# A change to a kernel

A Trainium2 kernel in Tile for eight cores. Each change is traced through the code before it is run; then its result is given, and at the end why.

## The inputs

From the reference program:

~~~python
kernel_name = 'mk_sandwich_d1_jaxref_r8_60c4e7'
~~~

The reference program's inputs, by name, type and shape, before any split over the cores:

~~~text
L0_attn_x: bfloat16 [2, 1024, 128]
L0_attn_Wq: bfloat16 [128, 1024]
L0_attn_Wk: bfloat16 [128, 1024]
L0_attn_Wv: bfloat16 [128, 1024]
L0_attn_Wo: bfloat16 [1024, 128]
L0_attn_bo: bfloat16 [128]
L0_attn_rel_pos_bias: bfloat16 [16, 128]
L0_ffn_Wfc_s: bfloat16 [128, 512]
L0_ffn_bfc_s: bfloat16 [512]
L0_ffn_Wproj_s: bfloat16 [512, 128]
L0_ffn_bproj_s: bfloat16 [128]
L0_ffn_Wr: bfloat16 [128, 8]
L0_ffn_Wfc: bfloat16 [8, 128, 512]
L0_ffn_bfc: bfloat16 [8, 512]
L0_ffn_Wproj: bfloat16 [8, 512, 128]
L0_ffn_bproj: bfloat16 [8, 128]
~~~

## The kernel

This version passes the check below.

~~~python
import functools
import numpy as np
import concourse.bass as bass
from concourse import mybir
from concourse.bass_isa import ReduceOp
ACT = mybir.ActivationFunctionType
ALU = mybir.AluOpType
F32, F16, BF16, U32, I32, U8 = mybir.dt.float32, mybir.dt.float16, mybir.dt.bfloat16, mybir.dt.uint32, mybir.dt.int32, mybir.dt.uint8
CORES = ("core_a", "core_b", "hbm")
GROUPS = [list(range(8))]
EPS = 1e-5
TRACE_MAX = 730.0
TRACE_PER_BIAS = 1200.0 / 64
def input_shard_spec():
    return {
        "L0_attn_Wq": (None, CORES),
        "L0_attn_Wk": (None, CORES),
        "L0_attn_Wv": (None, CORES),
        "L0_attn_rel_pos_bias": (CORES, None),
    }
def segments(par):
    def seg(j, off=0):
        c0 = (j + 1 - par) // 2
        return (j, c0, off)
    if par == 0:
        return [[seg(0)], [seg(2), seg(6, 384)], [seg(1), seg(5, 384)], [seg(3), seg(4, 256)]]
    return [[seg(0)], [seg(2), seg(6, 384)], [seg(1)], [seg(3), seg(7, 384)], [seg(4), seg(5, 256)]]
ORDER = [segments(0), segments(1)]
PAIRS = [[0, 1], [2, 3], [4, 5], [6, 8], [7]]
POOL_EM = {(0, 0), (0, 1), (1, 0), (1, 1), (1, 2)}
ACT_EV = {("q", 2)}
SPLIT_EV = set()
BRANCH = ("ex", 0, 0, 1)
LAST, HALVES = (1, 1, 4), [slice(0, 1), slice(1, 2)]
POOL_PP = (4, 5, 6, 8, 7)
SLOTS = {"S": 2, "m": 4}
FILL = 0.8
MM = 0.000513
def av_parts(par, b):
    k = len(ORDER[par])
    if (par, b) == (1, 1):
        return [((0, 1), 0, 4), ((2, 3), 0, 3), ((2, 3), 3, 4), ((2, 3), 4, 5)]
    return [((0, 1), 0, k), ((2,), 0, k), ((3,), 0, k)]
def graph():
    g = {}
    def add(key, eng, dur, deps, alloc=None, uses=(), row=False):
        g[key] = (eng, dur, list(deps), alloc, list(uses), row)
    for key, t in (("QK0", 8.15), ("xT0", 7.0), ("xTa", 9.55), ("E", 8.0), ("Wo", 17.5), ("Wf0", 13.0), ("Wf1", 16.0), ("Wp", 21.5)):
        add((key,), "X", t, [])
    add(("pj", "v", 0), "PE", 0.28, [("xT0",)], "m")
    add(("ev", "v", 0), "DVE", 0.6, [("pj", "v", 0)], None, [("pj", "v", 0)])
    for n, gr in [("k", 1), ("q", 2), ("k", 2), ("v", 1), ("k", 3), ("q", 1), ("v", 2), ("v", 3), ("q", 3)]:
        add(("pj", n, gr), "PE", 0.28, [("xTa",)], "m")
        act = (n, gr) in ACT_EV
        if (n, gr) in SPLIT_EV:
            add(("eh", n, gr), "ACT", 0.265, [("pj", n, gr)], None, [("pj", n, gr)])
            add(("ev", n, gr), "DVE", 0.331, [("pj", n, gr)], None, [("pj", n, gr)])
            continue
        add(("ev", n, gr), "ACT" if act else "DVE", 0.48 if act else 0.6, [("pj", n, gr)], None, [("pj", n, gr)])
    src = lambda n, gr: ([("QK0",)] if gr == 0 else [("ev", n, gr)]) + ([("eh", n, gr)] if (n, gr) in SPLIT_EV else [])
    prev = None
    for par in range(2):
        for b in range(2):
            for bi, bank in enumerate(ORDER[par]):
                js = [j for (j, _, _) in bank]
                deps = [d for j in js for d in src("k", 2 * b + j % 2)] + src("q", 2 * b + par) + ([prev] if prev else [])
                cols = sum((4 - c0) * 128 for (_, c0, _) in bank)
                q, e, m = ("qk", par, b, bi), ("ex", par, b, bi), ("em", par, b, bi)
                add(q, "PE", cols * MM, deps, "S", (), True)
                add(e, "ACT", 0.955 if (par, b, bi) == LAST else 0.905, [q], None, [q])
                single = len(bank) == 1
                pool = (par, bi) in POOL_EM
                add(m, "Pool" if pool else "DVE", (0.625 if single else 1.105) if pool else (0.21 if (par, b, bi) == LAST else 0.335),
                    [e, ("E",)])
                prev = q
            first = {}
            for k, (cs, b0, b1) in enumerate(av_parts(par, b)):
                need, cnt, vg = [], 0, set()
                for bi in range(b0, b1):
                    for (j, _, _) in ORDER[par][bi]:
                        c = sum(j <= 2 * c_ + par for c_ in cs)
                        if c:
                            cnt += 2 * c
                            need.append(("em", par, b, bi))
                            vg.add(("ev", "v", 2 * b + j % 2))
                a = ("av", par, b, k)
                cp = cs[0] // 2
                if cp not in first:
                    first[cp] = [a]
                    add(a, "PE", cnt * 0.034, need + list(vg), "m")
                else:
                    add(a, "PE", cnt * 0.034, need + list(vg) + [first[cp][-1]], None, [first[cp][0]])
                    first[cp].append(a)
            for cp in range(2):
                add(("nr", par, b, cp), "DVE", 0.56, [first[cp][-1]], None, [first[cp][0]])
                add(("ot", par, b, cp), "PE", 0.14, [("nr", par, b, cp)], "m")
                add(("oc", par, b, cp), "DVE", 0.335, [("ot", par, b, cp)], None, [("ot", par, b, cp)])
        add(("sd", par), "Pool", 0.12, [("oc", par, b, cp) for b in range(2) for cp in range(2)])
        add(("ld", par), "X", 2.2, [("sd", par)])
    for e in range(10):
        pool = e in POOL_PP
        dur = 0.1 if e == 9 else (1.105 if pool else 0.335)
        add(("pp", e), "Pool" if pool else "DVE", dur, [("Wf0" if e in (0, 1, 2, 3) else "Wf1",)])
    last = None
    for u in range(2):
        K = lambda n: (n, u)
        add(K("wo"), "PE", 0.62, [("ld", u), ("Wo",)], "m")
        add(K("s1"), "DVE", 0.62, [K("wo")], None, [K("wo")])
        add(K("p1"), "Pool", 0.505, [K("s1")])
        add(K("cv"), "DVE", 0.26, [K("wo")], None, [K("wo")])
        add(K("v2"), "DVE", 0.265, [K("cv"), K("p1")])
        add(K("p2"), "Pool", 0.505, [K("v2")])
        add(K("xi"), "DVE", 0.33, [K("s1"), K("p1")], None, [K("wo")])
        add(K("xn"), "DVE", 0.2, [K("xi"), K("p2")])
        add(K("x1"), "Pool", 0.55, [K("xi")])
        add(K("tp"), "PE", 0.07, [K("xn")], "m")
        add(K("xT"), "DVE", 0.135, [K("tp")], None, [K("tp")])
        add(K("rm"), "PE", 0.03, [K("xT"), ("pp", 9)], "m")
        add(K("rt"), "DVE", 0.36, [K("rm")], None, [K("rm")])
        add(K("rd"), "Pool", 0.35, [K("rt")])
        add(K("rg"), "ACT", 0.1, [K("rd")])
        add(K("ga"), "Pool", 1.0, [K("rg")])
        add(K("gt"), "PE", 0.07, [K("ga")], "m")
        add(K("gc"), "DVE", 0.135, [K("gt")], None, [K("gt")])
        for pr, es in enumerate(PAIRS):
            n = len(es)
            add(("up", u, pr), "PE", 0.225 * n, [K("xT")] + [("pp", e) for e in es] + ([("up", u, pr - 1)] if pr else []), "S")
            dur = 0.051 + 0.427 * n + (1.28 if u == 0 and pr == 0 else 0)
            deps = [("up", u, pr)] + ([("ex", 1, 1, 4)] if u == 0 else [])
            add(("ge", u, pr), "ACT", dur, deps, None, [("up", u, pr)])
            add(("dn", u, pr), "PE", 0.225 * n + (0.07 if 8 in es else 0), [("ge", u, pr), ("Wp",)] + ([K("gc")] if 8 in es else []), "m")
            add(("ac", u, pr), "DVE", 0.27 * n + (0.33 if pr == 3 else 0), [("dn", u, pr), K("ga")] + ([("ac", u, pr - 1)] if pr else []), None, [("dn", u, pr)])
        add(K("s3"), "DVE", 0.62, [("ac", u, 4)])
        add(K("p3"), "Pool", 0.505, [K("s3")])
        add(K("c3"), "DVE", 0.2, [K("s3")])
        add(K("z"), "DVE", 0.26, [K("c3"), K("p3"), K("x1")])
        add(K("so"), "Pool", 0.12, [K("z")])
        add(K("go"), "X", 2.2, [K("so")])
        add(K("do"), "X", 3.2, [K("go")])
    return g
BONUS = {}
EPS_T = 0.1
LAT = {("DVE", "DVE"): 0.125, ("PE", "PE"): 0.0, ("ACT", "ACT"): 0.0, ("Pool", "Pool"): 0.1}
def bonus(key):
    k = key[0]
    if k in ("av", "nr", "ot", "oc", "em") and key[1] == 0 or k == "sd" and key[1] == 0:
        return BON_A
    if k in ("wo", "s1", "p1", "cv", "v2", "xi", "p2", "xn", "tp", "xT", "rm", "rt", "rg", "ga", "gt", "gc", "up", "ge", "dn", "ac") and key[1] == 0:
        return BON_H
    return 0.0
BON_A, BON_H = 5.0, 0.0
def plan(start):
    g = graph()
    lat = lambda a, b: 0.0 if "X" in (a, b) else LAT.get((a, b), 0.19)
    succ = {k: [] for k in g}
    users = {k: [] for k in g}
    for k, (_, _, deps, _, uses, _) in g.items():
        for d in deps:
            succ[d].append(k)
        for t in uses:
            users[t].append(k)
    prio = {}
    def tail(k):
        if k not in prio:
            prio[k] = g[k][1] + max([tail(s) + lat(g[k][0], g[s][0]) for s in succ[k]], default=0.0)
        return prio[k]
    for k in g:
        tail(k)
    prio = {k: v + bonus(k) for k, v in prio.items()}
    free = dict(start)
    end, beg, order = {}, {}, []
    opened = {"S": [], "m": []}
    rowmode = False
    todo = list(g)
    while todo:
        cand = []
        for k in todo:
            eng, dur, deps, alloc, uses, row = g[k]
            if any(d not in end for d in deps):
                continue
            t = max([end[d] + lat(g[d][0], eng) for d in deps], default=0.0)
            if alloc:
                o = opened[alloc]
                if len(o) >= SLOTS[alloc]:
                    old = o[-SLOTS[alloc]]
                    if any(x not in end for x in users[old]):
                        continue
                    t = max([t] + [end[x] + 0.19 for x in users[old]])
            if eng != "X":
                t = max(t, free[eng])
                if eng == "PE" and row != rowmode:
                    t += 0.1
            cand.append((t, k))
        assert cand, todo
        t0 = min(c[0] for c in cand)
        e0 = {g[k][0] for t, k in cand if t <= t0 + 1e-9}
        pick = max(((prio[k], -t, k) for t, k in cand if g[k][0] in e0 and t <= t0 + (EPS_T if g[k][0] != "X" else 0)), key=lambda z: z[:2])
        k = pick[2]
        t = -pick[1]
        eng, dur, deps, alloc, uses, row = g[k]
        beg[k], end[k] = t, t + dur
        if eng != "X":
            free[eng] = t + dur
        if eng == "PE":
            rowmode = row
        if alloc:
            opened[alloc].append(k)
        order.append(k)
        todo.remove(k)
        if k == BRANCH:
            for e_ in free:
                free[e_] += 0.46
    return order, beg, end, g
START = {"PE": 7.9, "ACT": 8.15, "DVE": 8.52, "Pool": 8.0}
def kernel(tc, ins, outs):
    nc = tc.nc
    x = ins["L0_attn_x"][:, :, :].rearrange("b t d -> (b t) d")
    out = outs[0][:, :, :].rearrange("b t d -> (b t) d")
    cst = np.zeros((128, 136), dtype=np.float16)
    cst[:, 0:128] = np.eye(128)
    cst[:, 128:136] = np.arange(8)
    cst_d = nc.inline_tensor(cst, name="cst_c")
    toep = nc.dram_tensor("toep", [2, 128, 384], F16)
    items = []
    H = {}
    def at(t, fn, *a):
        items.append((t, len(items), fn, a))
    with tc.sbuf_pool(name="sb", bufs=1) as sb, tc.sbuf_pool(name="wk", bufs=6) as wk, \
            tc.psum_pool(name="psS", bufs=2) as psS, tc.psum_pool(name="psM", bufs=4) as psM:
        T = lambda shape, dt, name: sb.tile(shape, dt, name=name)
        X0 = T([128, 4, 128], BF16, "X0")
        xq = T([128, 2, 128], BF16, "xq")
        W = {n: T([128, 128], BF16, "W" + n) for n in "qkv"}
        cs = T([128, 136], F16, "cs")
        eye = cs[:, 0:128]
        iota = T([128, 8], F32, "iota")
        rel = T([2, 128], BF16, "rel")
        Wo = T([128, 8, 128], BF16, "Wo")
        bo = T([1, 128], BF16, "bo")
        Wfr = T([128, 4616], BF16, "Wfr")
        Wfb = T([128, 4616], BF16, "Wfb")
        Wfc = T([128, 4616], F16, "Wfc")
        bpr = T([9, 128], BF16, "bpr")
        Wps = T([128, 4, 128], BF16, "Wps")
        Wpe = T([128, 8, 4, 128], BF16, "Wpe")
        Wf = lambda e: Wfc[:, e * 512:(e + 1) * 512]
        Wp = lambda e: Wps[:, :, :] if e == 8 else Wpe[:, e, :, :]
        ones = T([1, 128], BF16, "ones")
        gf = T([2, 384], F16, "gf")
        nb = T([2, 1], F32, "nb")
        E = T([128, 2, 256], F16, "E")
        dsrc = T([128, 256], F16, "dsrc")
        junk = T([128, 1], F32, "junk")
        QT = [T([128, 4, 128], F16, f"QT{g}") for g in range(4)]
        KT = [T([128, 4, 128], F16, f"KT{g}") for g in range(4)]
        V1 = [T([128, 4, 2, 65], F16, f"V{g}") for g in range(4)]
        xT0 = T([128, 4, 128], F16, "xT0")
        xTo = T([128, 2, 128], F16, "xTo")
        xTa = T([128, 8, 2, 128], F16, "xTa")
        recv = [T([128, 8, 128], F16, f"recv{p}") for p in range(2)]
        send = [T([128, 8, 128], F16, f"send{p}") for p in range(2)]
        gath = [T([64, 8, 2, 128], BF16, f"gath{p}") for p in range(2)]
        osend = [T([128, 128], BF16, f"osend{p}") for p in range(2)]
        Wfc_d, Wfs_d, Wr_d = ins["L0_ffn_Wfc"], ins["L0_ffn_Wfc_s"], ins["L0_ffn_Wr"]
        def wf_part(e0, e1):
            nc.sync.dma_start(out=Wfr[1:128, e0 * 512:e1 * 512].rearrange("p (e h) -> p e h", e=e1 - e0),
                              in_=Wfc_d[e0:e1, 1:128, :].rearrange("e d h -> d e h"))
        def wf_row(e0, e1):
            nc.sync.dma_start(out=Wfb[1:128, e0 * 512:e1 * 512].rearrange("p (e h) -> p e h", e=e1 - e0),
                              in_=Wfc_d[e0:e1, 0:1, :].rearrange("e d h -> d e h").to_broadcast([127, e1 - e0, 512]))
        def loads_a():
            nc.scalar.dma_start(out=X0[:], in_=x[0:1024, :].rearrange("(i q p) d -> q p i d", q=2, p=128)[0])
            pid = nc.sync.partition_id()
            nc.sync.dma_start(out=xq[:], in_=x[bass.ds(pid * 256, 256), :].rearrange("(u p) d -> p u d", p=128))
            nc.scalar.dma_start(out=rel[:], in_=ins["L0_attn_rel_pos_bias"][:, :])
            nc.sync.dma_start(out=W["v"][:], in_=ins["L0_attn_Wv"][:, :])
            nc.scalar.activation(junk[:], dsrc[:, 0:1], ACT.Exp)
            nc.scalar.dma_start(out=W["q"][:], in_=ins["L0_attn_Wq"][:, :])
            nc.scalar.dma_start(out=W["k"][:], in_=ins["L0_attn_Wk"][:, :])
            nc.scalar.dma_start(out=cs[:], in_=cst_d[:, :])
            wf_part(0, 2)
        def hold():
            nc.vector.memset(Wfb[:, 0:1], 0.0)
        def loads_c():
            q = nc.sync
            wf_row(0, 4)
            q.dma_start(out=Wfr[0:1, 0:4096], in_=ins["L0_ffn_bfc"][:, :].rearrange("(o e) h -> o (e h)", o=1))
            q.dma_start(out=Wfr[0:1, 4096:4608], in_=ins["L0_ffn_bfc_s"][:].rearrange("(o h) -> o h", o=1))
            q.dma_start(out=Wfr[1:128, 4608:4616], in_=Wr_d[1:128, :])
            q.dma_start(out=Wfb[1:128, 4608:4616], in_=Wr_d[0:1, :].to_broadcast([127, 8]))
            wf_part(2, 8)
            wf_row(4, 8)
            q.dma_start(out=Wfr[1:128, 4096:4608], in_=Wfs_d[1:128, :])
            q.dma_start(out=Wfb[1:128, 4096:4608], in_=Wfs_d[0:1, :].to_broadcast([127, 512]))
            q.dma_start(out=Wo[:], in_=ins["L0_attn_Wo"][:, :].rearrange("(r p) d -> p r d", p=128))
            q.dma_start(out=bo[:], in_=ins["L0_attn_bo"][:].rearrange("(o d) -> o d", o=1))
            q.dma_start(out=bpr[0:8, :], in_=ins["L0_ffn_bproj"][:, :])
            q.dma_start(out=bpr[8:9, :], in_=ins["L0_ffn_bproj_s"][:].rearrange("(o d) -> o d", o=1))
            q.dma_start(out=Wpe[:], in_=ins["L0_ffn_Wproj"][:, :, :].rearrange("e (p c) d -> p e c d", c=4))
            q.dma_start(out=Wps[:], in_=ins["L0_ffn_Wproj_s"][:, :].rearrange("(p c) d -> p c d", c=4))
        def prep(eng, lo, hi):
            eng.tensor_tensor(Wfc[:, lo:hi], Wfr[:, lo:hi], Wfb[:, lo:hi], ALU.subtract)
        mh = T([128, 8], F32, "mh")
        xn2 = [T([128, 128], F16, f"xn2{u}") for u in range(2)]
        mask = T([128, 256], U8, "mask")
        hind = T([128, 2], F32, "hind")
        chk = T([1, 1], I32, "chk")
        def setup():
            nc.vector.memset(dsrc[:], 0.25)
            nc.gpsimd.memset(gf[:, 0:127], 0.0)
            nc.gpsimd.memset(gf[:, 255:384], 1.0)
            nc.gpsimd.memset(mh[:], -0.5)
            nc.gpsimd.memset(hind[:], 0.0)
            nc.gpsimd.memset(hind[0:64, 0:1], 1.0)
            nc.gpsimd.memset(hind[64:128, 1:2], 1.0)
            for u in range(2):
                nc.gpsimd.memset(xn2[u][:, 0:1], 1.0)
            nc.gpsimd.memset(ones[:], 1.0)
            for g in range(4):
                nc.gpsimd.memset(V1[g][:, :, :, 64:65], 1.0)
            nc.vector.memset(Wfb[0:1], 0.0)
            nc.vector.memset(Wfr[0:1, 4608:4616], 0.0)
        def toeplitz_w():
            nc.vector.tensor_scalar(nb[:], rel[:, 0:1], -1.0 / 64, None, ALU.mult)
            nc.scalar.activation(gf[:, 127:255], rel[:, ::-1], ACT.Exp, bias=nb[:], scale=1.0 / 64)
            nc.sync.dma_start(out=toep[:, :, :], in_=gf[:].unsqueeze(1).to_broadcast([2, 128, 384]))
            tap = bass.AP(tensor=toep, offset=127, ap=[[383, 128], [128 * 384, 2], [1, 256]])
            nc.sync.dma_start(out=E[:, :, :], in_=tap)
        at(0.0, setup)
        at(0.1, loads_a)
        at(2.3, toeplitz_w)
        def dummy(n, cols=256):
            d = psM.tile([128, 512], F32, name="dum", tag="m")
            for _ in range(n):
                nc.tensor.matmul(d[:, 0:cols], dsrc[:, 0:128], dsrc[:, 0:cols], start=True, stop=True)
        st = T([128, 6, 6], F32, "st")
        mv = T([128, 6, 2], F32, "mv")
        ve = T([128, 6], F32, "ve")
        rs = T([128, 6], F32, "rs")
        nm = T([128, 6], F32, "nm")
        xn0 = T([128, 6, 128], F16, "xn0")
        blk = lambda i: X0[:, i, :] if i < 4 else xq[:, i - 4, :]
        def ln1_stats(lo, hi):
            for i in range(lo, hi):
                nc.vector.bn_stats(st[:, i, :], blk(i))
            for i in range(lo, hi):
                nc.vector.bn_aggr(mv[:, i, :], st[:, i, :])
            nc.vector.tensor_scalar(ve[:, lo:hi], mv[:, lo:hi, 1], EPS, None, ALU.add)
            nc.gpsimd.tensor_tensor(rs[:, lo:hi], ve[:, lo:hi], mh[:, lo:hi], ALU.pow)
        xc = T([128, 2, 128], F32, "xc")
        def ln1_nm(lo, hi):
            nc.vector.scalar_tensor_tensor(nm[:, lo:hi], mv[:, lo:hi, 0], -1.0, rs[:, lo:hi], ALU.mult, ALU.mult)
        def ln1_norm(lo, hi, act=False):
            for i in range(lo, hi):
                if act:
                    nc.scalar.activation(xn0[:, i, :], blk(i), ACT.Identity, bias=nm[:, i:i + 1], scale=rs[:, i:i + 1])
                else:
                    nc.vector.tensor_scalar(xn0[:, i, :], blk(i), mv[:, i, 0:1], rs[:, i:i + 1], ALU.subtract, ALU.mult)
        tps = {}
        def ln1_t(lo, hi):
            k = lo // 4
            if k not in tps:
                tps[k] = psM.tile([128, 4, 128], F16, name=f"tp1{k}", tag="m")
            for i in range(lo, hi):
                nc.tensor.transpose(tps[k][:, i - 4 * k, :], xn0[:, i, :], eye)
        def ln1_c(k):
            if k:
                nc.vector.tensor_copy(xTo[:], tps[k][:, 0:2, :])
            else:
                nc.scalar.activation(xT0[:], tps[k][:], ACT.Copy)
        def own():
            nc.vector.tensor_copy(iota[:], cs[:, 128:136])
            for u in range(2):
                nc.vector.tensor_scalar(xc[:, u, :], xq[:, u, :], mv[:, 4 + u, 0:1], None, ALU.subtract)
        gaps = {}
        cur = [None]
        def fill(region):
            n = int(max(0.0, gaps.get(cur[0], 0.0) - 0.25) / 0.131 * FILL)
            w = min(256, region.shape[-1])
            for _ in range(n * 256 // w):
                nc.tensor.matmul(region[:, 0:w], dsrc[:, 0:128], dsrc[:, 0:w], start=True, stop=True)
        def emit(key):
            cur[0] = key
            run[key[0]](*key[1:])
        def xsrc(g, i):
            if g == 0:
                return xT0[:, i, :]
            b, par = g // 2, g % 2
            return xTa[:, 4 * b + i, par, :]
        def xall(g):
            if g == 0:
                return xT0[:, :, :]
            b, par = g // 2, g % 2
            return xTa[:, 4 * b:4 * b + 4, par, :]
        ps = {}
        def psum(key, shape, dt, tag):
            pool = psS if tag == "S" else psM
            ps[key] = pool.tile(shape, dt, name="p" + key[0], tag=tag)
            return ps[key]
        def pj(n, g):
            p = psum(("pj", n, g), [128, 4, 128], F32, "m")
            fill(p[:].rearrange("p a b -> p (a b)"))
            if n == "v":
                for i in range(4):
                    nc.tensor.matmul(p[:, i, :], xsrc(g, i), W["v"][:], start=True, stop=True)
            else:
                nc.tensor.matmul(p[:], W[n][:], xall(g), start=True, stop=True)
        def ev(n, g, act=None):
            p = ps["pj", n, g]
            if n == "v":
                src, dst = p[:].rearrange("p i (h e) -> p i h e", h=2), V1[g][:, :, :, 0:64]
            elif (n, g) in SPLIT_EV:
                src, dst = p[:, 2:4], (QT if n == "q" else KT)[g][:, 2:4]
            else:
                src, dst = p[:], (QT if n == "q" else KT)[g][:]
            if act if act is not None else (n, g) in ACT_EV:
                nc.scalar.activation(dst, src, ACT.Copy)
            else:
                nc.vector.tensor_copy(dst, src)
        def eh(n, g):
            nc.scalar.activation((QT if n == "q" else KT)[g][:, 0:2], ps["pj", n, g][:, 0:2], ACT.Copy)
        Pt = {(par, b, bi): T([128, 2, 512], F16, f"P{par}{b}{bi}") for par in range(2) for b in range(2) for bi in range(len(ORDER[par]))}
        where = {}
        Sd = {}
        def qk(par, b, bi):
            S = psum(("qk", par, b, bi), [128, 2, 512], F32, "S")
            fill(S[:, 0, :])
            for (j, c0, off) in ORDER[par][bi]:
                n = (4 - c0) * 128
                for h in range(2):
                    hs = slice(64 * h, 64 * h + 64)
                    nc.tensor.matmul(S[:, h, off:off + n], KT[2 * b + j % 2][hs, j // 2, :],
                                     QT[2 * b + par][hs, c0:4, :].rearrange("p a b -> p (a b)"), start=True, stop=True)
        def ex(par, b, bi):
            P = Pt[par, b, bi]
            for hs in HALVES if (par, b, bi) == LAST else [slice(0, 2)]:
                nc.scalar.activation(P[:, hs], ps["qk", par, b, bi][:, hs], ACT.Exp, scale=1.0 / 64)
            Sd["P", par, b, bi] = P
            for (j, c0, off) in ORDER[par][bi]:
                where[par, b, j] = (P, c0, off)
        def em(par, b, bi):
            P = Sd["P", par, b, bi]
            bank = ORDER[par][bi]
            eng = nc.gpsimd if (par, bi) in POOL_EM else nc.vector
            kinds = [1 if j % 2 == par else 0 for (j, _, _) in bank]
            Ek = [E[:, :, 128:256], E[:, :, 0:128]]
            if len(bank) == 1:
                pv, ev = P[:, :, 0:128], Ek[kinds[0]]
            else:
                off = bank[1][2]
                pv = P[:].rearrange("p h (s q) -> p h s q", s=512 // 128)[:, :, 0:off // 128 + 1:off // 128, :]
                if kinds[0] == kinds[1]:
                    ev = Ek[kinds[0]].unsqueeze(2).to_broadcast([128, 2, 2, 128])
                else:
                    ev = E[:].rearrange("p h (k q) -> p h k q", k=2)
                    if kinds[0] == 0:
                        ev = ev[:, :, ::-1, :]
            for hs in HALVES if (par, b, bi) == LAST else [slice(0, 2)]:
                eng.tensor_tensor(pv[:, hs], pv[:, hs], ev[:, hs], ALU.mult)
        def av(par, b, k):
            parts = av_parts(par, b)
            cs_, b0, b1 = parts[k]
            cp = cs_[0] // 2
            lead = min(i for i, p_ in enumerate(parts) if p_[0][0] // 2 == cp)
            first = k == lead
            if first:
                ps["O", par, b, cp] = psum(("av", par, b, k), [128, 2, 2, 65], F32, "m")
                fill(ps["O", par, b, cp][:].rearrange("p a b c -> p (a b c)"))
            O = ps["O", par, b, cp]
            for h in range(2):
                for c in cs_:
                    js = [j for bank in ORDER[par][b0:b1] for (j, _, _) in bank if j <= 2 * c + par]
                    for j in js:
                        P, c0, off = where[par, b, j]
                        o = off + (c - c0) * 128
                        nc.tensor.matmul(O[:, c % 2, h, :], P[:, h, o:o + 128], V1[2 * b + j % 2][:, j // 2, h, :],
                                         start=first, stop=True, skip_group_check=True)
                        first = False
        def nr(par, b, cp):
            O = ps["O", par, b, cp]
            r = wk.tile([128, 2, 2, 1], F32, name="r")
            nc.vector.reciprocal(r[:], O[:, :, :, 64:65])
            on = wk.tile([128, 2, 2, 64], F16, name="on")
            nc.vector.tensor_tensor(on[:], O[:, :, :, 0:64], r[:].to_broadcast([128, 2, 2, 64]), ALU.mult)
            Sd["on", par, b, cp] = on
        def ot(par, b, cp):
            on = Sd["on", par, b, cp]
            t = psum(("ot", par, b, cp), [128, 2, 128], F16, "m")
            for c in range(2):
                nc.tensor.transpose(t[:, c, :], on[:, c].rearrange("p h e -> p (h e)"), eye)
        def oc(par, b, cp):
            nc.vector.copy_predicated(send[par][:, 4 * b + 2 * cp:4 * b + 2 * cp + 2, :].rearrange("p a b -> p (a b)"), mask[:],
                                      ps["ot", par, b, cp][:].rearrange("p a b -> p (a b)"))
        G = {}
        def guard_a():
            p = psM.tile([128, 2, 64], F32, name="gA", tag="m")
            for k, n in enumerate("qk"):
                for h in range(2):
                    hs = slice(64 * h, 64 * h + 64)
                    nc.tensor.matmul(p[hs, k, :], W[n][:, hs], W[n][:, hs], start=True, stop=True)
            A = T([128, 2, 64], F32, "gAs")
            nc.scalar.activation(A[:], p[:], ACT.Copy)
            G["A"] = A
        def guard_r():
            dr = T([2, 128], F32, "gdr")
            nc.gpsimd.tensor_scalar(dr[:], rel[:], rel[:, 0:1], TRACE_PER_BIAS, ALU.subtract, ALU.mult)
            G["dr"] = dr
        def guard_n():
            A = G["A"]
            N = psM.tile([128, 2, 64], F32, name="gN", tag="m")
            for k in range(2):
                for h in range(2):
                    hs = slice(64 * h, 64 * h + 64)
                    nc.tensor.matmul(N[hs, k, :], A[hs, k, :], A[hs, 1 - k, :], start=True, stop=True)
            G["N"] = N
        def guard_s():
            G["Ns"] = T([128, 64], F32, "gNs")
            nc.scalar.activation(G["Ns"][:], G["N"][:, 1, :], ACT.Copy)
        def guard_b():
            pr = T([128, 64], F32, "gpr")
            G["tr"] = T([128, 1], F32, "gtr")
            nc.vector.scalar_tensor_tensor(pr[:], G["N"][:, 0, :], 1.0, G["Ns"][:], ALU.mult, ALU.mult, accum_out=G["tr"][:])
            em_ = T([2, 1], F16, "gem")
            nc.vector.tensor_reduce(em_[:], G["dr"][:], axis=mybir.AxisListType.X, op=ALU.max, apply_absolute_value=True)
            G["em"] = em_
        def guard_c():
            v = psM.tile([1, 2], F32, name="gv", tag="m")
            nc.tensor.matmul(v[:], G["tr"][:], hind[:], start=True, stop=False)
            nc.tensor.matmul(v[:], G["em"][:], cs[0:2, 0:2], start=False, stop=True)
            G["v"] = v
        def guard_e():
            v = G["v"]
            le = T([1, 2], F32, "gle")
            both = T([1, 1], F32, "gboth")
            nc.vector.tensor_scalar(le[:], v[:], TRACE_MAX, None, ALU.is_le)
            nc.gpsimd.tensor_tensor(both[:], le[:, 0:1], le[:, 1:2], ALU.mult)
            nc.gpsimd.tensor_scalar(chk[:], both[:], -1.0, 1.0, ALU.mult, ALU.add)
        def guard_d():
            G["rv"] = nc.values_load_multi_w_load_instructions(
                chk[0:1, 0:1], min_val=0, max_val=1, skip_runtime_bounds_check_because="a flag made by a comparison")[1][0]
        def guard_if():
            with tc.If(G["rv"] > 0):
                fallback()
        fb = dict(row=T([2, 384], F32, "frow"), Bt=T([128, 2, 256], F32, "fB"), K=T([128, 2048], F16, "fK"),
                  Q=T([128, 2048], F16, "fQ"), V=T([128, 2048], F16, "fV"), S=T([128, 8, 1024], F32, "fS"),
                  R=T([128, 1024], F32, "fR"), M=T([128, 1024], F32, "fM"))
        bt_d = nc.dram_tensor("toepb", [2, 128, 384], F32)
        def fallback():
            Sp = [psS.tile([128, 1024], F32, name="fSp", tag="S") for _ in range(2)]
            Mp = [psM.tile([128, 512], F32, name="fM", tag="m") for _ in range(4)]
            sem = tc.alloc_semaphore("fallback")
            done = [0, None]
            def op(eng, name, *a, n=1, **kw):
                if done[0] and (eng is not done[1] or n > 1):
                    eng.wait_ge(sem, done[0])
                getattr(eng, name)(*a, **kw).then_inc(sem, n)
                done[0] += n
                done[1] = eng if n == 1 else None
            v, pe, act, sp, gp = nc.vector, nc.tensor, nc.scalar, nc.sync, nc.gpsimd
            row, Bt, Kf, Qf, Vf, Ss, R, M = [fb[k][:] for k in ("row", "Bt", "K", "Q", "V", "S", "R", "M")]
            Pf = [Pt[k][:].rearrange("p h q -> p (h q)") for k in sorted(Pt)[-8:]]
            fin = tc.alloc_semaphore("fallback_done")
            used = [row, Bt, Kf, Qf, Vf, Ss, R, M, xTa[:], rel[:], mask[:], E[:], QT[0][:], send[0][:], send[1][:], bt_d[:, :, :]]
            used += Pf + [t[:] for t in Sp + Mp] + [W[n][:] for n in "qkv"] + [Pt[0, 0, bi][:] for bi in range(2)]
            with tc.tile_critical(name="true_max", done={(fin, 1): used}):
                op(v, "memset", row[:, 0:128], -1e30)
                op(v, "memset", row[:, 255:384], 0.0)
                op(v, "tensor_scalar", row[:, 127:255], rel[:, ::-1], rel[:, 0:1], None, ALU.subtract)
                op(v, "memset", Ss, -1e30)
                op(sp, "dma_start", out=bt_d[:, :, :], in_=row.unsqueeze(1).to_broadcast([2, 128, 384]), n=16)
                op(sp, "dma_start", out=Bt, in_=bass.AP(tensor=bt_d, offset=127, ap=[[383, 128], [128 * 384, 2], [1, 256]]), n=16)
                for n, dst in (("k", Kf), ("q", Qf), ("v", Vf)):
                    for g in range(4):
                        if n == "v":
                            for i in range(4):
                                op(pe, "matmul", Mp[g][:, i * 128:(i + 1) * 128], xTa[:, 2 * g + i // 2, i % 2, :], W[n][:], start=True, stop=True)
                        else:
                            op(pe, "matmul", Mp[g][:], W[n][:], xTa[:, 2 * g:2 * g + 2].rearrange("p r u f -> p (r u f)"), start=True, stop=True)
                    for g in range(4):
                        op(act, "activation", dst[:, g * 512:(g + 1) * 512], Mp[g][:], ACT.Copy)
                for b in range(2):
                    t0 = b * 1024
                    for h in range(2):
                        hs = slice(64 * h, 64 * h + 64)
                        for j in range(8):
                            for q0 in range(j // 4 * 512, 1024, 512):
                                op(pe, "matmul", Sp[j % 2][:, q0:q0 + 512], Kf[hs, t0 + j * 128:t0 + j * 128 + 128],
                                   Qf[hs, t0 + q0:t0 + q0 + 512], start=True, stop=True)
                            if j % 2:
                                for i in (j - 1, j):
                                    op(act, "activation", Ss[:, i, i * 128:], Sp[i % 2][:, i * 128:], ACT.Copy)
                        for j in range(8):
                            d = slice(j * 128, min(j * 128 + 256, 1024))
                            op(v, "tensor_tensor", Ss[:, j, d], Ss[:, j, d], Bt[:, h, 0:d.stop - d.start], ALU.add)
                        op(v, "tensor_reduce", R, Ss.rearrange("p j q -> p q j"), axis=mybir.AxisListType.X, op=ALU.max)
                        op(gp, "partition_all_reduce", M, R, 128, ReduceOp.max)
                        op(v, "tensor_tensor", Ss, Ss, M.unsqueeze(1).to_broadcast([128, 8, 1024]), ALU.subtract)
                        for j in range(8):
                            op(act, "activation", Pf[j], Ss[:, j, :], ACT.Exp, scale=1.0 / 64)
                        for j in range(1, 8):
                            op(v, "tensor_tensor", R, R if j > 1 else Pf[0], Pf[j], ALU.add)
                        op(gp, "partition_all_reduce", M, R, 128, ReduceOp.add)
                        op(v, "reciprocal", M, M)
                        for k in range(2):
                            for j in range(4 * k + 4):
                                op(pe, "matmul", Mp[k][:], Vf[:, t0 + j * 128:t0 + j * 128 + 128], Pf[j][:, k * 512:(k + 1) * 512],
                                   start=(j == 0), stop=(j == 4 * k + 3))
                        for k in range(2):
                            for par in range(2):
                                sl = slice(k * 512, (k + 1) * 512)
                                op(v, "tensor_tensor", send[par][hs, 4 * b + 2 * k:4 * b + 2 * k + 2, :],
                                   Mp[k][hs, :].rearrange("p (c a q) -> p c a q", a=2, q=128)[:, :, par, :],
                                   M[hs, sl].rearrange("p (c a q) -> p c a q", a=2, q=128)[:, :, par, :], ALU.mult)
                op(v, "memset", mask[:], 0)
                op(v, "memset", E[:], 1.0)
                op(v, "memset", W["q"][:], 0.0)
                op(v, "memset", QT[0][:], 0.0)
                for bi in range(2):
                    op(v, "memset", Pt[0, 0, bi][:], 1.0)
                v.wait_ge(sem, done[0])
                v.memset(fb["R"][:], 0.0).then_inc(fin, 1)
        F = {0: {}, 1: {}}
        LN_SRC = {"1": lambda u: ps["wo", u][:], "2": lambda u: F[u]["x1"][:], "3": lambda u: F[u]["acc"][0][:]}
        def ln_stats(k, u):
            s6 = wk.tile([128, 6], F32, name="st2")
            m2 = wk.tile([128, 2], F32, name="mv2")
            v2 = wk.tile([128, 1], F32, name="ve2")
            nc.vector.bn_stats(s6[:], LN_SRC[k](u))
            nc.vector.bn_aggr(m2[:], s6[:])
            nc.vector.tensor_scalar(v2[:], m2[:, 1:2], EPS, None, ALU.add)
            F[u]["m" + k], F[u]["v" + k] = m2, v2
        def ln_pow(k, u):
            r2 = wk.tile([128, 1], F32, name="rs2")
            nc.gpsimd.tensor_tensor(r2[:], F[u]["v" + k][:], mh[:, 0:1], ALU.pow)
            F[u]["r" + k] = r2
        def ln_cen(k, u):
            t = wk.tile([128, 128], F32, name="cen")
            nc.vector.tensor_scalar(t[:], LN_SRC[k](u), F[u]["m" + k][:, 0:1], None, ALU.subtract)
            F[u]["t" + k] = t
        def wo(u):
            y = psum(("wo", u), [128, 128], F32, "m")
            fill(y[:])
            nc.tensor.matmul(y[:], ones[:], bo[:], start=True, stop=False)
            for r in range(8):
                nc.tensor.matmul(y[:], recv[u][:, r, :], Wo[:, r, :], start=False, stop=(r == 7))
        def cv(u):
            prod = wk.tile([128, 128], F32, name="prod")
            c2 = wk.tile([128, 1], F32, name="c2")
            nc.vector.scalar_tensor_tensor(prod[:], ps["wo", u][:], 2.0 / 128, xc[:, u, :], ALU.mult, ALU.mult, accum_out=c2[:])
            F[u]["c2"] = c2
        def v2(u):
            a2 = wk.tile([128, 1], F32, name="a2")
            b2 = wk.tile([128, 1], F32, name="b2")
            nc.vector.tensor_scalar(a2[:], F[u]["m1"][:, 1:2], F[u]["r1"][:], F[u]["c2"][:], ALU.mult, ALU.add)
            nc.vector.tensor_scalar(b2[:], a2[:], F[u]["r1"][:], ve[:, 4 + u:5 + u], ALU.mult, ALU.add)
            F[u]["v2"] = b2
        def xi(u):
            mr = wk.tile([128, 1], F32, name="mr")
            nc.vector.tensor_tensor(mr[:], F[u]["m1"][:, 0:1], F[u]["r1"][:], ALU.mult)
            x1c = sb.tile([128, 128], F32, name=f"x1c{u}")
            nc.vector.scalar_tensor_tensor(x1c[:], ps["wo", u][:], F[u]["r1"][:], xc[:, u, :], ALU.mult, ALU.add)
            F[u].update(x1c=x1c, mr=mr)
        def x1(u):
            dm = wk.tile([128, 1], F32, name="dm")
            nc.gpsimd.tensor_tensor(dm[:], mv[:, 4 + u, 0:1], F[u]["mr"][:], ALU.subtract)
            x1_ = sb.tile([128, 128], F32, name=f"x1{u}")
            nc.gpsimd.tensor_scalar(x1_[:], F[u]["x1c"][:], dm[:], None, ALU.add)
            F[u]["x1"] = x1_
        def xn(u):
            nc.vector.tensor_scalar(xn2[u][:, 1:128], F[u]["x1c"][:, 1:128], F[u]["mr"][:], F[u]["r2"][:],
                                    ALU.subtract, ALU.mult)
        def tp(u):
            nc.tensor.transpose(psum(("tp", u), [128, 128], F16, "m")[:], xn2[u][:], eye)
        def xT(u):
            xT_ = sb.tile([128, 128], F16, name=f"xT2{u}")
            nc.vector.tensor_copy(xT_[:], ps["tp", u][:])
            F[u]["xT"] = xT_
        def rm(u):
            lp = psum(("rm", u), [128, 8], F32, "m")
            nc.tensor.matmul(lp[:], F[u]["xT"][:], Wfc[:, 4608:4616], start=True, stop=True)
        def rt(u):
            m8 = wk.tile([128, 8], F32, name="m8")
            i8 = wk.tile([128, 8], U32, name="i8")
            nc.vector.max_with_indices(m8[:], i8[:], ps["rm", u][:])
            F[u].update(m8=m8, i8=i8)
        def rd(u):
            d = wk.tile([128, 1], F32, name="d")
            nc.gpsimd.tensor_tensor(d[:], F[u]["m8"][:, 1:2], F[u]["m8"][:, 0:1], ALU.subtract)
            fi = wk.tile([128, 2], F32, name="fi")
            nc.gpsimd.tensor_copy(fi[:], F[u]["i8"][:, 0:2])
            F[u].update(d=d, fi=fi)
        def rg(u):
            th = wk.tile([128, 1], F32, name="th")
            nc.scalar.activation(th[:], F[u]["d"][:], ACT.Tanh, scale=0.5)
            F[u]["th"] = th
        def ga(u):
            th, fi = F[u]["th"], F[u]["fi"]
            g1 = wk.tile([128, 1], F32, name="g1")
            g2 = wk.tile([128, 1], F32, name="g2")
            nc.gpsimd.tensor_scalar(g1[:], th[:], -0.5, 0.5, ALU.mult, ALU.add)
            nc.gpsimd.tensor_scalar(g2[:], th[:], 0.5, 0.5, ALU.mult, ALU.add)
            ga_ = wk.tile([128, 8], F32, name="ga")
            gb = wk.tile([128, 8], F32, name="gb")
            gate = sb.tile([128, 9], F32, name=f"gate{u}")
            gate16 = wk.tile([128, 9], F16, name="gate16")
            nc.gpsimd.tensor_scalar(ga_[:], iota[:], fi[:, 0:1], g1[:], ALU.is_equal, ALU.mult)
            nc.gpsimd.tensor_scalar(gb[:], iota[:], fi[:, 1:2], g2[:], ALU.is_equal, ALU.mult)
            nc.gpsimd.memset(gate[:, 8:9], 1.0)
            nc.gpsimd.tensor_tensor(gate[:, 0:8], ga_[:], gb[:], ALU.add)
            nc.gpsimd.tensor_copy(gate16[:], gate[:])
            F[u].update(gate=gate, gate16=gate16)
        def gt(u):
            nc.tensor.transpose(psum(("gt", u), [9, 128], F16, "m")[:], F[u]["gate16"][:], eye)
        def gc(u):
            gT = sb.tile([9, 128], F16, name=f"gT{u}")
            nc.vector.tensor_copy(gT[:], ps["gt", u][:])
            F[u].update(gT=gT)
        def up(u, pr):
            Hh = psum(("up", u, pr), [128, 2, 512], F32, "S")
            fill(Hh[:, 0, :])
            for k, e in enumerate(PAIRS[pr]):
                for c in range(4):
                    nc.tensor.matmul(Hh[:, k, c * 128:(c + 1) * 128], Wf(e)[:, c::4], F[u]["xT"][:],
                                     start=True, stop=True)
        def ge(u, pr):
            n = len(PAIRS[pr])
            h = wk.tile([128, 2, 512], F16, name="h")
            nc.scalar.activation(h[:, 0:n, :], ps["up", u, pr][:, 0:n, :], ACT.Gelu_apprx_tanh)
            F[u, pr] = h
        def dn(u, pr):
            h = F[u, pr]
            Y = psum(("dn", u, pr), [128, 2, 128], F32, "m")
            fill(Y[:].rearrange("p a b -> p (a b)"))
            for k, e in enumerate(PAIRS[pr]):
                for c in range(4):
                    nc.tensor.matmul(Y[:, k, :], h[:, k, c * 128:(c + 1) * 128], Wp(e)[:, c, :],
                                     start=(c == 0), stop=(c == 3 and e < 8))
                if e == 8:
                    nc.tensor.matmul(Y[:, k, :], F[u]["gT"][:], bpr[:], start=False, stop=True)
        def ac(u, pr):
            Y = ps["dn", u, pr]
            if pr == 0:
                F[u]["acc"] = [sb.tile([128, 128], F32, name=f"acc{u}{k}") for k in range(2)]
            acc, gate = F[u]["acc"], F[u]["gate"]
            for k, e in enumerate(PAIRS[pr]):
                a, y, g_ = acc[k][:], Y[:, k, :], gate[:, e:e + 1]
                if pr == 0:
                    nc.vector.tensor_scalar(a, y, g_, None, ALU.mult)
                elif e == 8:
                    nc.vector.tensor_tensor(a, y, a, ALU.add)
                else:
                    nc.vector.scalar_tensor_tensor(a, y, g_, a, ALU.mult, ALU.add)
            if pr == 3:
                nc.vector.tensor_tensor(acc[0][:], acc[0][:], acc[1][:], ALU.add)
        def z(u):
            nc.vector.scalar_tensor_tensor(osend[u][:], F[u]["t3"][:], F[u]["r3"][:], F[u]["x1"][:], ALU.mult, ALU.add)
        def do(u):
            nc.sync.dma_start(out=out.rearrange("(r u p t) d -> u p r (t d)", r=8, u=2, t=2)[u],
                              in_=gath[u][:].rearrange("p r t d -> p r (t d)"))
        def pp(e):
            lo, hi = (e * 512, e * 512 + 512) if e < 9 else (4608, 4616)
            prep(nc.gpsimd if e in POOL_PP else nc.vector, lo, hi)
        with tc.collective(replica_groups=GROUPS, sems=5,
                           shared_outs=[xTa[:], recv[0][:], recv[1][:], gath[0][:], gath[1][:]]) as cc:
            s = cc.sems
            def bcast(k, dst, src, wait=True, **kw):
                n = cc.remote_dma_broadcast_einops(dst[:], src[:], remote_sem=s[k], **kw)
                cc.wait_inc(s[k], n, acquire=[dst[:]])
            def gather_x():
                n = cc.remote_dma_broadcast_einops(xTa[:].rearrange("p r u f -> p r (u f)"), xTo[:].rearrange("p u f -> p (u f)"),
                                                   remote_sem=s[0], repeat="R P F -> S P R F")
                cc.wait_inc(s[0], n, acquire=[xTa[:]])
            at(0.5, dummy, 15)
            at(2.7, ln1_stats, 0, 2)
            at(2.8, ln1_stats, 2, 4)
            at(2.6, guard_r)
            at(2.85, guard_a)
            at(2.86, dummy, 2)
            at(2.87, guard_n)
            at(2.88, dummy, 5)
            at(4.55, ln1_nm, 0, 2)
            at(4.6, ln1_stats, 4, 6)
            at(4.65, ln1_norm, 0, 1, True)
            at(4.66, guard_s)
            at(4.67, ln1_norm, 1, 2, True)
            at(5.3, ln1_norm, 2, 4)
            at(5.4, ln1_t, 0, 4)
            at(5.41, guard_b)
            at(5.45, dummy, 1)
            at(5.46, guard_c)
            at(6.0, ln1_norm, 4, 6)
            at(6.1, ln1_t, 4, 6)
            at(6.11, guard_e)
            at(6.15, ln1_c, 0)
            at(6.2, ln1_c, 1)
            at(6.25, gather_x)
            at(6.7, lambda: nc.gpsimd.memset(mask[:], 1))
            at(6.76, guard_d)
            at(6.5, pj, "q", 0)
            at(6.51, ev, "q", 0, False)
            at(6.6, pj, "k", 0)
            at(6.61, ev, "k", 0, True)
            at(6.7, dummy, 3)
            at(6.75, own)
            at(7.0, hold)
            at(7.1, loads_c)
            def sd(par):
                bcast(1 + par, recv[par], send[par], rearrange="R P S F -> S P R F")
            def so(u):
                bcast(3 + u, gath[u], osend[u], repeat="R (P t) F -> S P R t F", sizes=dict(t=2))
            run = dict(pj=pj, ev=ev, qk=qk, ex=ex, em=em, av=av, nr=nr, ot=ot, oc=oc, sd=sd, so=so, wo=wo, x1=x1, cv=cv, v2=v2, xi=xi, eh=eh,
                       xn=xn, tp=tp, xT=xT, rm=rm, rt=rt, rd=rd, rg=rg, ga=ga, gt=gt, gc=gc, up=up, ge=ge, dn=dn, ac=ac,
                       z=z, do=do, pp=pp)
            for k in "123":
                run["s" + k] = functools.partial(ln_stats, k)
                run["p" + k] = functools.partial(ln_pow, k)
                run["c" + k] = functools.partial(ln_cen, k)
            order, beg, end, g = plan(START)
            idle = START["PE"]
            for key in order:
                if g[key][0] == "PE":
                    gaps[key] = beg[key] - idle
                    idle = end[key]
                if key[0] in run:
                    at(8.3, emit, key)
                if key == BRANCH:
                    at(8.3, guard_if)
            with tc.manual_schedule():
                for _, _, fn, a in sorted(items, key=lambda z: (z[0], z[1])):
                    fn(*a)
~~~

## The check

Each version is built for the chip and then run in the instruction-level simulator with its race detector on. The run must end, and the outputs must be finite and agree with the reference within bounds. A version can fail by a data race, a semaphore race, a deadlock, NaN or inf, wrong values, a read of memory that it has not written, or a refusal by the build. The simulator fills memory that was never written with NaN and refuses most reads of bytes that still belong to an earlier tile. Tile gives a tile its slot at its first write; tiles of one tag take their slots in the order in which the code first writes them, while other ready work may be reordered; a deadlock over slots is found when the kernel is built. The race detector takes semaphore waits and drains, with what follows from them, as order. Queue order serves between TensorE's matmuls and transposes, except in the row-tile case below; on another engine it does not order a compute instruction's write after an earlier compute instruction's read, whatever the distance. It also counts as data races, when nothing orders them, two engines on one PSUM bank and 32-partition quadrant, reads included; two matmuls from different row tiles of one tiling mode into one bank and quadrant; and two Pool instructions in which different Q7 cores both read or both write the same 16 partitions, the cores being counted from each operand's start partition. A wait on an engine's compute instruction covers its earlier compute instructions. Most reads of SBUF or PSUM bytes last written under another tensor's name are refused, padding included.

## Change 1, to the kernel above

~~~diff
--- before.py
+++ after.py
@@ -9,7 +9,7 @@
 CORES = ("core_a", "core_b", "hbm")
 GROUPS = [list(range(8))]
 EPS = 1e-5
-TRACE_MAX = 730.0
+TRACE_MAX = 1.0
 TRACE_PER_BIAS = 1200.0 / 64
 def input_shard_spec():
     return {
@@ -555,7 +555,7 @@
                     eng.wait_ge(sem, done[0])
                 getattr(eng, name)(*a, **kw).then_inc(sem, n)
                 done[0] += n
-                done[1] = eng if n == 1 else None
+                done[1] = eng if eng is nc.tensor else None
             v, pe, act, sp, gp = nc.vector, nc.tensor, nc.scalar, nc.sync, nc.gpsimd
             row, Bt, Kf, Qf, Vf, Ss, R, M = [fb[k][:] for k in ("row", "Bt", "K", "Q", "V", "S", "R", "M")]
             Pf = [Pt[k][:].rearrange("p h q -> p (h q)") for k in sorted(Pt)[-8:]]
~~~

### Trace

1. Hunk 1 lowers `TRACE_MAX` from 730.0 to 1.0, the bound in `guard_e` behind `le`, `both`, `chk` and the register of `tc.If`. Hunk 2 alters only `done[1]` in `op`: it keeps the engine after a TensorE operation and becomes None after any other. It touches the waits on semaphore `fallback`; no shape, pool tag or buffer changes.

2. Hunk 1. `nc.vector.tensor_scalar(le[:], v[:], TRACE_MAX, None, ALU.is_le)`, then `chk` = 1 - product. `v` sums a trace from the weights and 18.75 times the largest bias difference. The draws are left out, so whether `v` exceeds 1 is not printed. Not taken, the path is the passing one. Taken, `fallback()` runs, so it is traced as taken.

3. Hunk 2, first trips. Operation 1 (`memset row[:, 0:128]`) has `done[0]` 0 and does not wait. Operation 2 waits for 1, operation 3 for 2. Operation 3 writes `row[:, 127:255]`, overlapping column 127 of operation 1; the added wait orders the two. After `memset Ss` the count is 4; the first DMA waits for 4 and brings it to 20, the second waits for 20 and brings it to 36. Each wait is the sum of all earlier increments.

4. Could a wait be met by different increments? Only one non-TensorE operation is in flight at once. TensorE runs without inner waits, and the next engine waits for the whole total. Projections add 8 + 8 + 20 = 36, giving 72. Each (b, h) adds 12 + 8 + 8 + 3 + 8 + 7 + 2 + 12 + 4 = 64, so 328 after four; six memsets give 334. A self-wait asks only for increments of earlier instructions, so no cycle arises. The Trainium skill's DMA page advises a dedicated semaphore, zero at its first DMA; this one holds 4. The full total still means landed data, since nothing else is in flight; whether a tool objects is not printed.

5. TensorE without waits: do row tiles collide? Within one h all score matmuls use `Kf[hs, ...]` with one `hs`. Between h=0 and h=1 stand ACT, DVE and Pool operations with waits. AV matmuls use all 128 rows, and the next score matmul waits for the `send` writes. For j=0,1 the writes go to `Sp[0]` and `Sp[1]`, ACT copies both, and j=2 waits for the copies. No bank is shared between engines unordered.

6. Is anything read unwritten? j=5 writes columns 512 to 1023 of `Sp[1]`; the copy reads from 640. j=7 reads from 896. `Ss` columns below the diagonal hold -1e30. `row` is covered by 0:128, 127:255 and 255:384. `Bt` comes from offset 127 + 383p, that is column 127 - p + q of row p, within 384. `Pf` is the last eight of 18 `Pt` tiles, (1,0,2) to (1,1,4), written by Exp before the sum. `Mp` banks are fully written before each read.

7. Values: `Ss` plus `Bt` gives causal scores with bias minus `rel[:, 0:1]`, as `E` does. Subtracting M from -1e30 leaves about -1e30, so later heads keep the mask. Exp yields at most 1, and every query has its diagonal key, so the sum is positive. AV takes `Vf` block j as stationary, giving features by queries. Query block 4k + 2c + a goes to `send[a]`, slot 4b + 2k + c, matching `oc`. All heads, batches, k and parities fill `send`.

8. Afterwards, `mask` 0 makes `copy_predicated` keep `send`. `E`, the first two `Pt` tiles, `QT[0]` and `Wq` receive finite values. QT groups projected earlier stay ordinary; their products are discarded. Are those writes ordered with neighbours? `done={(fin, 1): used}` lists `E`, `mask`, `W`, `Pt`, `send` and the PSUM tiles, and `fin` rises only after `v.wait_ge(sem, done[0])`, so 334 operations have completed.

9. Legality: ACT and DVE read PSUM, Pool only the SBUF tiles R and M; the final multiply has one PSUM input. The inside of `partition_all_reduce` is left out; its wait and increment form is unchanged.

10. Weighing: no certain fault. Forecast: a pass, whichever way the branch goes. The riskiest new access is the newly executed same-engine DVE rewriting, such as `row` column 127 and `Ss` in place; `done[1] = eng if eng is nc.tensor else None` closes it. Residual risk lies in the shared DMA semaphore and in unseen handling of the critical section.

Verdict before the run: it passes the check (chance of passing: 80 in 100).

### Result

The version passed the check.

## Why change 1 passed

A near version failed with a data race:

~~~text
concourse.bass_interp.WorkerRaceCondition: Worker process crashed during simulation: 1 (exit code 1), 2 (exit code 1), 3 (exit code 1), 4 (exit code 1), 5 (exit code 1), 6 (exit code 1), 7 (exit code 1), 8 (exit code 1)
Worker 1 raised bass_rust.RaceCondition: Single-core race (core 0)
WRITE(frow_182) without proper synchronization with prior op WRITE(frow_182) which is DVE instruction #35, but this WRITE is only synchronized with DVE instructions through #28.
Prior Instruction I-381 : DVE Memset out=[dt.float32@frow_182_set:[[384, 2], [1, 128]]] mode=Const constant=4048155338  update:S[fallback]++1 layer=timed_kernel
[cut]
~~~

From that version to this one:

~~~diff
--- before.py
+++ after.py
@@ -556,5 +556,5 @@
                 getattr(eng, name)(*a, **kw).then_inc(sem, n)
                 done[0] += n
-                done[1] = eng if n == 1 else None
+                done[1] = eng if eng is nc.tensor else None
             v, pe, act, sp, gp = nc.vector, nc.tensor, nc.scalar, nc.sync, nc.gpsimd
             row, Bt, Kf, Qf, Vf, Ss, R, M = [fb[k][:] for k in ("row", "Bt", "K", "Q", "V", "S", "R", "M")]
~~~

The place most likely to break is `fallback()`, where one DVE instruction rewrites bytes of an earlier one. `op(v, "memset", row[:, 0:128], -1e30)` and `op(v, "tensor_scalar", row[:, 127:255], ...)` both write column 127.

The deciding rule comes from the message, with the check's list of what counts as order: DVE queue order alone did not order this write after the earlier write. The near version set `done[1] = eng if n == 1 else None`, so consecutive DVE operations skipped `eng.wait_ge(sem, done[0])`. Its message names prior DVE Memset I-381 on `frow_182`, 128 columns wide, instruction #35, with the later write synchronized only through #28. The later write is cut off, but the code leaves only the `tensor_scalar`, since the one other write to `row`, `row[:, 255:384]`, does not overlap.

With `done[1] = eng if eng is nc.tensor else None`, only consecutive TensorE operations skip the wait, and the check accepts queue order there except between different row tiles of one tiling mode in one bank and quadrant. Score matmuls of one `h` share `hs`, and waited operations separate the two heads. Every other operation after the first waits for the full running total, which ends at 334.

The kernel before change 1 contained the same unsafe line; the larger `TRACE_MAX` likely left the branch untaken in its run. The near run shows the branch entered, and the line differing from it does not affect the flag, so the fallback ran here too and its values agreed.

The trace in hindsight. The forecast was right. Step 3 decided it: operation 3 overlaps column 127 of operation 1, and the added wait orders the two.

Step 8 is false in "334 operations have completed": 334 is the semaphore count. Two DMAs supply 32 of it, so the operations number 4 + 2 + 36 + 256 + 6 = 304.

The recount confirms 36, 72, 64 per head and batch, and 328. Step 2 left open whether the branch is taken, since the draws are left out; the near message, with `S[fallback]` updating, settles that. Step 9 rested on the left-out inside of `partition_all_reduce`, and step 4 left a doubt about the DMA semaphore starting at 4; the run raised neither in the simulator, which settles nothing for the chip.

To carry over. When a changed threshold makes a hand-synchronized fallback run, check each pair of overlapping writes on one non-TensorE engine for a semaphore wait, because the near version's race shows that queue order did not serve there.
